# A change to a kernel

A Trainium2 kernel in raw Bass. Each change is traced through the code before it is run; then its result is given, and at the end why.

## The inputs

The reference program's inputs, by name, type and shape:

~~~text
x: float32 [4, 256, 256]
ctx_2048: float32 [4, 256, 256]
L0_xattn_Wi: float32 [768, 16]
L0_xattn_bi: float32 [16]
L0_xattn_Wf: float32 [768, 16]
L0_xattn_bf: float32 [16]
L0_xattn_ln_scale: float32 [256]
L0_ffn_Wr: float32 [256, 32]
L0_ffn_Wg: float32 [32, 256, 176]
L0_ffn_Wu: float32 [32, 256, 176]
L0_ffn_Wd: float32 [32, 176, 256]
L0_ffn_Wsg: float32 [256, 704]
L0_ffn_Wsu: float32 [256, 704]
L0_ffn_Wsd: float32 [704, 256]
L0_ffn_Wse: float32 [256, 1]
~~~

## The kernel

This version passes the check below. Parts that the changes do not touch are left out, as marked.

~~~python
import concourse.bass as bass
from concourse import mybir
from contextlib import ExitStack
ALU = mybir.AluOpType
ACT = mybir.ActivationFunctionType
AX = mybir.AxisListType
F32 = mybir.dt.float32
F32R = mybir.dt.float32r
BF16 = mybir.dt.bfloat16
U32 = mybir.dt.uint32
I32 = mybir.dt.int32
P = 128
NEG = -1.0e30
def xattn_moe_kernel(nc: bass.Bass, x, ctx, Wi, bi, Wf, bf, ln_scale, Wr, Wg, Wu, Wd, Wsg, Wsu, Wsd, Wse, out):
    B, S, H = x.shape
    NH = Wi.shape[1]
    DH = H // NH
    NE, _, F = Wg.shape
    FS = Wsg.shape[1]
    TOPK = 4
    CAP = 32
    TB = S // P
    NT = B * TB
    KC = H // P
    HC = NH // KC
    GH = 4
    NG = NH // GH
    UB = TB * NG
    NU = B * UB
    HP = 32
    FCH = [(c, min(P, FS - c)) for c in range(0, FS, P)]
    NF = len(FCH)
    EG = P // CAP
    NJ = NE // EG
    FK = F // 2
    RC = NE + 2
    XW = H + NE
    LAST = NU + 12
    assert (B, S, H, NH, NE, F) == (4, 256, 256, 16, 32, 176) and TB == KC == 2 and DH == 16
    rows = nc.dram_tensor("routed_rows", (NT * P, XW), F32, kind="Internal").ap()
    with ExitStack() as es:
        at = [16512]
        def place(name, shape, dt, where=None):
            size = 2 if dt == BF16 else 4
            for n in shape[1:]:
                size *= n
            size = -(-size // 32) * 32
            if where is None:
                where = at[0]
                at[0] += size
            assert where + size <= 229344, (name, where + size)
            return nc.alloc_sbuf_tensor_at(name, shape, dt, offset=where)
        def sem(name):
            return es.enter_context(nc.semaphore(name))
# ... lines 55 to 69 left out
        th = place("th", [P, 2, S], F32)
        s1 = place("s1", [P, 2, S], F32)
        hf = place("hf", [P, 2, S], F32)
        h_hi = place("h_hi", [P, 3, S], F32R)
        h_lo = place("h_lo", [P, 3, S], F32R)
        ident = place("ident", [P, P], F32)
# ... lines 76 to 80 left out
        ones_b = place("ones_b", [P, P], BF16)
        slot_no = place("slot_no", [P, CAP], BF16)
        expert_no = place("expert_no", [P, NE], F32)
# ... lines 84 to 93 left out
        i8f = place("i8f", [P, TB, 8], F32)
        eq4 = place("eq4", [P, NE, TOPK], F32)
        sel = place("sel", [P, TB, NE], F32)
        sel_b = place("sel_b", [P, TB, NE], BF16)
        nmax = place("nmax", [P, TB], F32)
        ex = place("ex", [P, TB, NE], F32)
        ssum = place("ssum", [P, TB], F32)
        rsum = place("rsum", [P, TB], F32)
        gate = place("gate", [P, NT], F32)
        sofar = place("sofar", [P, NE], F32)
        sofar_b = place("sofar_b", [P, TB, NE], BF16)
        vt = place("vt", [P, TB, NE], F32)
        vb = place("vb", [P, TB, NE], BF16)
        idxf = place("idxf", [P, NJ, 2], F32)
# ... lines 108 to 113 left out
        at[0] = slot0_at + 4 * (EG * 2 * KC * F + EG * 2 * H)
# ... lines 115 to 154 left out
        att_end = at[0]
        up_bytes, down_bytes = 4 * EG * 2 * KC * F, 4 * EG * 2 * H
        slots_at = [slot0_at] + [att_at + n * (up_bytes + down_bytes) for n in range(3)] + [wu_hi_at]
        NS = len(slots_at)
        we_up = [place(f"we_up{n}", [P, EG, 2, KC, F], F32, a) for n, a in enumerate(slots_at)]
        we_dn = [place(f"we_dn{n}", [P, EG, 2, H], F32, a + up_bytes) for n, a in enumerate(slots_at)]
        at[0] = att_at + 3 * (up_bytes + down_bytes)
        NX = 4
        back = place("back", [P, 2, NT * P], F32R)
        xe = place("xe", [P, NX, XW], F32)
        xeT = place("xeT", [P, 2, KC, P], F32)
# ... lines 166 to 168 left out
        ehT = place("ehT", [FK, 2, P], F32)
        y_hi = place("y_hi", [P, 2, H], F32R)
        y_lo = place("y_lo", [P, 2, H], F32R)
        assert at[0] <= 229344, at[0]
        print("END", att_end, at[0])
        bank = [es.enter_context(nc.psum_tensor(f"bank{n}", [P, 512], F32)) for n in range(8)]
        qk_ps, arg_ps, pv_ps, ht_ps, up_ps, down_ps, misc_ps = bank[0:2], bank[2], bank[3], bank[4], bank[5], bank[6], bank[7]
        acc_ps, eup_ps, back_ps, edn_ps = bank[0:4], bank[4], bank[5], bank[6]
# ... lines 177 to 202 left out
        def unit(n):
            b, u = divmod(n, UB)
            i, g = divmod(u, NG)
            return b, i, g, g // (NG // KC), g % (NG // KC)
        def tok(b, i):
            return slice(b * S + i * P, b * S + (i + 1) * P)
        up_steps = {(b + 1) * UB + 5 + f + (2 if b == B - 2 and f >= NF // 2 else 0): (b, f) for b in range(B) for f in range(NF)}
        def ffn_at(n, lag):
            return up_steps.get(n - lag)
        def after_batch(n, u):
            b = (n - u) // UB - 1
            return b if (n - u) % UB == 0 and 0 <= b < B else None
        @block.sync
        def _(sp):
            def load_batch(b):
                sp.dma_start(x_sb[:, TB * b:TB * b + TB, :], x[b].rearrange("(i p) h -> p i h", p=P)).then_inc(x_in[b], 16)
                sp.dma_start(ctx_sb[:, TB * b:TB * b + TB, :], ctx[b].rearrange("(i p) h -> p i h", p=P)).then_inc(ctx_in[b], 16)
            load_batch(0)
            sp.wait_ge(s["pads_zero"], 3)
            with nc.allow_non_contiguous_dma(reason="rows of 16 gates"):
# ... lines 223 to 226 left out
                for b in range(B):
                    sp.dma_start(bias[32 * b:32 * b + NH, 0:1], bi.rearrange("(h a) -> h a", a=1)).then_inc(bias_in, 16)
                    sp.dma_start(bias[32 * b:32 * b + NH, 1:2], bf.rearrange("(h a) -> h a", a=1)).then_inc(bias_in, 16)
                sp.dma_start(wr_raw[:, :, 0:NE], Wr.rearrange("(k p) e -> p k e", p=P)).then_inc(wr_in, 16)
                sp.dma_start(wr_raw[:, :, NE:NE + 1], Wse.rearrange("(k p) e -> p k e", p=P)).then_inc(wr_in, 16)
            sp.dma_start(ln_bc[:, :], ln_scale.rearrange("(a h) -> a h", a=1).broadcast_to([P, H])).then_inc(ln_in, 16)
# ... lines 233 to 238 left out
            def load_arg_l(b):
                sp.dma_start(arg_l[0:3 * NH, b, :], a_part[32 * b:32 * b + NH, :, :]).then_inc(argl_in[b], 16)
            def load_arg_r(b, c):
                if b > 0:
                    sp.wait_ge(s["arg_ready"], UB * (b - 1) + NG + (NG // KC) * (c + 1))
                for part in range(3):
                    sp.dma_start(arg_r[48 + part:49 + part, c, :, :], m_part[32 * b + HC * c:32 * b + HC * c + HC, part, :]).then_inc(argr_in[c], 16)
            def load_slot(j):
                n = j % NS
                sp.dma_start(we_up[n][:, :, 0, :, :], Wg[EG * j:EG * j + EG].rearrange("e (p k) f -> p e k f", k=KC)).then_inc(slot_in[n], 16)
                sp.dma_start(we_up[n][:, :, 1, :, :], Wu[EG * j:EG * j + EG].rearrange("e (p k) f -> p e k f", k=KC)).then_inc(slot_in[n], 16)
                sp.dma_start(we_dn[n][0:FK, :, :, :], Wd[EG * j:EG * j + EG].rearrange("e (p k) h -> p e k h", k=2)).then_inc(slot_in[n], 16)
# ... lines 251 to 278 left out
        def _(pool):
            count = [0]
            def link(ins):
                count[0] += 1
                ins.then_inc(s["pool_chain"], 1)
                pool.wait_ge(s["pool_chain"], count[0])
            def band(view, op, base, pattern, mult, fill=1.0):
                return pool.affine_select(out=view, in_=view, compare_op=op, fill=fill, base=base, pattern=pattern, channel_multiplier=mult)
# ... lines 287 to 306 left out
            def weigh_values(b, c):
                pool.wait_ge(s["vaug_ready"], b + 1)
                if b == 0 and c == 0:
                    pool.wait_ge(s["wtnm_ready"], 2)
                if b > 0:
                    pool.wait_ge(s["st_ready"], KC * (b - 1) + c + 1)
                w = wtnm[:, 0, 32 * b + HC * c:32 * b + HC * c + HC].unsqueeze(2).broadcast_to([P, HC, HP])
                pool.tensor_tensor(wv[:, c, :, :], vaug[:, b % 2, 0, HC * c:HC * c + HC, :], w, ALU.mult).then_inc(s["wv_ready"], 1)
# ... lines 315 to 349 left out
                    pool.tensor_tensor(h_lo[0:w, m % 3, :], hf[0:w, m % 2, :], h_hi[0:w, m % 3, :].bitcast(F32), ALU.subtract).then_inc(s["hlo_ready"], 1)
# ... lines 351 to 353 left out
            for j in range(NJ):
                if j == 0:
                    pool.wait_ge(s["pv_done"], NU)
                    pool.wait_ge(s["ht_ready"], NT)
                    pool.wait_ge(s["norm1"], NT)
                    pool.wait_ge(s["x_new"], NT)
                if j >= NX:
                    pool.wait_ge(s["xet_ready"], j - NX + 1)
                    pool.wait_ge(s["wslot_ready"], j - NX + 1)
                pool.indirect_dma_start(xe[:, j % NX, :], None, rows[:, :], bass.IndirectOffsetOnAxis(ap=idx[:, j:j + 1], axis=0)).then_inc(xe_in[j % NX], 16)
        @block.scalar
        def _(act):
            count = [0]
            def link(ins):
                count[0] += 1
                ins.then_inc(s["act_chain"], 1)
                act.wait_ge(s["act_chain"], count[0])
            def build_qbd(m):
                b, c = divmod(m, KC)
                if m >= 2:
                    act.wait_ge(s["qk_ready"], UB * (b - 1) + NG + (NG // KC) * (c + 1))
                for h in range(HC):
                    ins = act.activation(qbd[:, c, h, :], qT[:, c, b * S:(b + 1) * S], ACT.Copy, scale=row_head[:, h // GH, h % GH:h % GH + 1])
                ins.then_inc(s["qbd_ready"], 1)
            def weight_hi(m):
                if m == 0:
                    act.wait_ge(wr_in, 32)
                elif m == 1:
                    act.wait_ge(stage_in, 64)
                raw, hi, lo = weight_parts[m]
                act.activation(hi, raw, ACT.Copy).then_inc(s["weight_hi"], 1)
            act.wait_ge(s["rows_made"], 1)
            act.activation(arg_r[0:3 * NH, :, :, :].rearrange("p c h s -> p (c h) s"),
                           head_rows[0:3 * NH, :, :].rearrange("p c h -> p (c h)").unsqueeze(2).broadcast_to([3 * NH, NH, S]), ACT.Copy).then_inc(s["selector_ready"], 1)
            for n in range(2 * B):
                b = n // 2
                act.wait_ge(s["tposed"], n + 1)
                dst = (ctxT if n % 2 == 0 else qT)[:, :, b * S:(b + 1) * S]
                act.activation(dst, bank[n % 4][:, :].rearrange("p (c t) -> p c t", c=KC), ACT.Copy).then_inc(s["t_evac"], 1)
            act.wait_ge(s["t_evac"], 2)
            act.wait_ge(s["heads_made"], 2)
            build_qbd(0)
            build_qbd(1)
            act.wait_ge(s["gates_ln_in"], 1)
            act.activation(nm[:, :], g1[:, :], ACT.Exp, scale=-1.0).then_inc(s["gates_e"], 1)
            act.wait_ge(s["gates_e"], 1)
            act.activation(nm[:, :], nm[:, :], ACT.Ln, bias=1.0).then_inc(s["gates_l"], 1)
            act.wait_ge(s["a_ready"], 1)
            act.activation(wfac[:, :], aa[:, 0:P], ACT.Exp, bias=negA0[:, :]).then_inc(s["fac_ready"], 1)
            act.activation(rfac[:, :], mm_[:, P:S], ACT.Exp, scale=-1.0, bias=mm_[:, P - 1:P]).then_inc(s["fac_ready"], 1)
            act.activation(nm[:, :], nm[:, :], ACT.Exp, scale=-1.0).then_inc(s["fac_ready"], 1)
            act.wait_ge(s["fact_ready"], 1)
            act.activation(wtnm[:, 1:3, :], ht_ps[:, P:3 * P].rearrange("p (a t) -> p a t", a=2), ACT.Copy, bias=1e-6).then_inc(s["wtnm_ready"], 1)
            act.activation(wtnm[:, 0, :], ht_ps[:, 0:P], ACT.Copy).then_inc(s["wtnm_ready"], 1)
            for n in range(LAST + 1):
                if n < NU:
                    act.wait_ge(s["arg_ready"], n + 1)
                    if n >= 2:
                        act.wait_ge(s["c_ready"], n - 1)
                    act.activation(dd[:, n % 2, :, :], arg_ps[:, :].rearrange("p (h t) -> p h t", h=GH), ACT.Exp).then_inc(s["d_ready"], 1)
                if n < len(weight_parts):
                    weight_hi(n)
                b, u = divmod(n, UB)
                if b + 1 < B and u in (5, 7):
                    if b == 0 and u == 5:
                        act.wait_ge(s["t_evac"], 2 * B)
                    build_qbd(KC * (b + 1) + (u - 5) // 2)
                bf_ = ffn_at(n, 1)
                if bf_:
                    b, f = bf_
                    m = NF * b + f
                    w = FCH[f][1]
                    act.wait_ge(s["h_ready"], m + 1)
                    if m >= 3:
                        act.wait_ge(s["downf_done"], m - 2)
                    act.activation(h_hi[0:w, m % 3, :], hf[0:w, m % 2, :], ACT.Copy).then_inc(s["hhi_ready"], 1)
                if n >= 4 and n % 4 == 0 and n // 4 - 1 < NT:
                    k = n // 4 - 1
                    act.wait_ge(s["pv_done"], 4 * k + 4)
                    if k >= 2:
                        act.wait_ge(s["ht_ready"], k - 1)
                    act.activation(hT[:, k % 2, :, :], pv_ps[:, :].rearrange("p (g t) -> p g t", g=NG), ACT.Copy).then_inc(s["pv_evac"], 1)
                b = after_batch(n, 4)
                if b is not None:
                    act.wait_ge(s["x2t_ready"], b + 1)
                    if b >= 2:
                        act.wait_ge(s["up_ready"], NF * (b - 1))
                        act.wait_ge(s["logits_ready"], b - 1)
                    act.activation(x2t_hi[:, b % 2, :, :], misc_ps[:, :].rearrange("p (c t) -> p c t", c=KC), ACT.Copy).then_inc(s["x2hi_ready"], 1)
                b = after_batch(n, 6)
                if b is not None:
                    act.wait_ge(s["nmax_ready"], b + 1)
                    for i in range(TB):
                        act.activation(ex[:, i, :], lg[:, i, 0:NE], ACT.Exp, bias=nmax[:, i:i + 1]).then_inc(s["ex_ready"], 1)
                    act.activation(gate[:, TB * b:TB * b + TB], lg[:, :, NE], ACT.Tanh, scale=0.5).then_inc(s["gate_th"], 1)
                b = after_batch(n, 7)
                if b is not None:
                    act.wait_ge(s["rw_ready"], b + 1)
                    act.dma_start(rows[b * S:(b + 1) * S, :].rearrange("(i p) w -> p i w", p=P), x2w[:, b % 2, :, :]).then_inc(rows_out[b], 16)
                bf_ = ffn_at(n, 0)
                if bf_:
# ... lines 455 to 457 left out
                    act.wait_ge(s["up_ready"], m + 1)
                    if m >= 2:
                        act.wait_ge(s["h_ready"], m - 1)
                    act.activation(th[0:w, m % 2, :], up_ps[0:w, 0:S], ACT.Tanh, scale=0.5).then_inc(s["th_ready"], 1)
            for j in range(-1, NJ):
                if j + 1 < NJ:
                    act.wait_ge(s["xet_ready"], j + 2)
                    act.activation(xeT[:, (j + 1) % 2, :, :], misc_ps[:, 0:KC * P].rearrange("p (c t) -> p c t", c=KC), ACT.Copy).then_inc(s["xet_evac"], 1)
                    act.wait_ge(s["eup_ready"], j + 2)
                    if j >= 0:
                        act.wait_ge(s["eh_ready"], j + 1)
                    act.activation(eth[:, :], eup_ps[:, 0:F], ACT.Tanh, scale=0.5).then_inc(s["eth_ready"], 1)
                    act.wait_ge(s["back_ready"], j + 2)
                    if j >= 1:
                        act.wait_ge(s["comb_done"], j)
                    act.activation(back[:, (j + 1) % 2, :], back_ps[:, :].bitcast(BF16), ACT.Copy).then_inc(s["back_evac"], 1)
                    act.wait_ge(s["edn_ready"], j + 2)
                    act.wait_ge(s["wslot_ready"], j + 2)
                    if j >= 1:
                        act.wait_ge(s["comb_done"], j)
                    act.activation(y_hi[:, (j + 1) % 2, :], edn_ps[:, 0:H], ACT.Copy, scale=wslot[:, j + 1:j + 2]).then_inc(s["yhi_ready"], 1)
        @block.tensor
        def _(pe):
# ... lines 481 to 526 left out
            for n in range(LAST + 1):
                if n < NU:
# ... lines 529 to 535 left out
                    if n == 0:
                        pe.wait_ge(s["t_evac"], 2 * B)
                    pe.matmul(arg_ps[:, :], arg_l[:, b, i * P:(i + 1) * P], arg_r[:, c, GH * r:GH * r + GH, i * P:(i + 1) * P], start=True, stop=False)
                    pe.matmul(arg_ps[:, :], ident_b[:, :], causal[:, :].unsqueeze(1).broadcast_to([P, GH, P]), start=False, stop=True).then_inc(s["arg_ready"], 1)
                    if i == 0 and r == 0:
                        pe.wait_ge(s["qbd_ready"], KC * b + c + 1)
                    if n >= 2:
                        pe.wait_ge(s["c_ready"], n - 1)
                    pe.matmul(qk_ps[n % 2][:, :], ctxT[:, c, tok(b, i)], qbd[:, c, GH * r:GH * r + GH, i * P:(i + 1) * P],
                              start=True, stop=True).then_inc(s["qk_ready"], 1)
                if 1 <= n <= NU:
                    values(n - 1)
# ... lines 548 to 590 left out
                if b is not None:
                    pe.wait_ge(s["sel_ready"], b + 1)
                    if b == 0:
                        pe.wait_ge(s["routing_ready"], 1)
                    for i in range(TB):
                        pe.matmul(misc_ps[:, NE * i:NE * i + NE], ones_b[:, :], sofar_b[:, i, :], start=True, stop=False)
                        last = pe.matmul(misc_ps[:, NE * i:NE * i + NE], before_b[:, :], sel_b[:, i, :], start=False, stop=True)
                    last.then_inc(s["excl_ready"], 1)
                b = after_batch(n, 8)
# ... lines 600 to 607 left out
                if bf_:
# ... lines 609 to 613 left out
                    if f == 0:
                        pe.wait_ge(s["x2lo_ready"], b + 1)
                        pe.wait_ge(s["state_ready"], min(KC * (b + 2), KC * B))
                    if m >= 1:
                        pe.wait_ge(s["h_ready"], m)
                    for gu in range(2):
                        for k in range(KC):
                            for q, (ws, xs) in enumerate(((wu_hi, x2t_hi), (wu_hi, x2t_lo), (wu_lo, x2t_hi))):
                                last = pe.matmul(up_ps[0:w, gu * S:(gu + 1) * S], ws[:, k, gu, f0:f0 + w], xs[:, b % 2, k, :],
                                                 start=(k == 0 and q == 0), stop=(k == KC - 1 and q == 2))
                    last.then_inc(s["up_ready"], 1)
                bf_ = ffn_at(n, 2)
                if bf_:
                    b, f = bf_
                    m = NF * b + f
                    w = FCH[f][1]
                    pe.wait_ge(s["hlo_ready"], m + 1)
                    if f == 0 and b > 0:
                        pe.wait_ge(s["base_ready"], b)
# ... lines 633 to 637 left out
            def rows_T(j):
                pe.wait_ge(xe_in[j % NX], 16 * (j // NX + 1))
                if j == 0:
                    pe.wait_ge(s["idx_added"], B)
                else:
                    pe.wait_ge(s["eht_evac"], j)
                xv = xe[:, j % NX, 0:H].rearrange("p (m k) -> p k m", k=KC)
                for k in range(KC):
                    last = pe.transpose(misc_ps[:, k * P:(k + 1) * P], xv[:, k, :], ident[:, :])
                last.then_inc(s["xet_ready"], 1)
            def back_T(j):
                if j == 0:
                    pe.wait_ge(s["h_ready"], NF * B)
                else:
                    pe.wait_ge(s["back_evac"], j)
                for t in range(NT):
                    pk = pick[:, t, P * j:P * (j + 1)]
                    last = pe.transpose(back_ps[:, :].bitcast(BF16)[:, t * P:(t + 1) * P], pk, ident_b[:, :])
                last.then_inc(s["back_ready"], 1)
            def expert_up(j):
                pe.wait_ge(s["xet_evac"], j + 1)
                pe.wait_ge(slot_in[j % NS], 48 * (j // NS + 1))
                if j == 0:
                    pe.wait_ge(s["norm1"], NT)
                else:
                    pe.wait_ge(s["eh_ready"], j)
                for k in range(KC):
                    for e in range(EG):
                        last = pe.matmul(eup_ps[32 * e:32 * e + 32, 0:2 * F], xeT[:, j % 2, k, 32 * e:32 * e + 32], we_up[j % NS][:, e, :, k, :],
                                         start=(k == 0), stop=(k == KC - 1), skip_group_check=True)
                last.then_inc(s["eup_ready"], 1)
            def hidden_T(j):
                pe.wait_ge(s["eh_ready"], j + 1)
                ev = eh[:, :].rearrange("p (m k) -> p k m", k=2)
                for k in range(2):
                    last = pe.transpose(misc_ps[0:FK, k * P:(k + 1) * P], ev[:, k, :], ident[:, :])
                last.then_inc(s["eht_ready"], 1)
            def expert_down(j):
                pe.wait_ge(s["eht_evac"], j + 1)
                if j == 0:
                    pe.wait_ge(s["base_ready"], B)
                else:
                    pe.wait_ge(s["ylo_ready"], j)
                for k in range(2):
                    for e in range(EG):
                        last = pe.matmul(edn_ps[32 * e:32 * e + 32, 0:H], ehT[:, k, 32 * e:32 * e + 32], we_dn[j % NS][0:FK, e, k, :],
                                         start=(k == 0), stop=(k == 1), skip_group_check=True)
                last.then_inc(s["edn_ready"], 1)
            def combine(j):
                pe.wait_ge(s["back_evac"], j + 1)
                pe.wait_ge(s["ylo_ready"], j + 1)
                if j == 0:
                    pe.wait_ge(s["pv_evac"], NT)
                for t in range(NT):
                    for q, ys in enumerate((y_hi, y_lo)):
                        last = pe.matmul(acc_ps[t // 2][:, (t % 2) * H:(t % 2 + 1) * H], back[:, j % 2, t * P:(t + 1) * P], ys[:, j % 2, :],
                                         start=(j == 0 and q == 0 and t % 2 == 0), stop=(j == NJ - 1 and q == 1), skip_group_check=True)
                    if j == NJ - 1 and t % 2 == 1:
                        last.then_inc(s["acc_ready"], 1)
                if j < NJ - 1:
                    last.then_inc(s["comb_done"], 1)
            for j in range(-1, NJ):
                if j + 1 < NJ:
                    rows_T(j + 1)
                    back_T(j + 1)
                    expert_up(j + 1)
                if j >= 0:
                    combine(j)
                if j + 1 < NJ:
                    hidden_T(j + 1)
                    expert_down(j + 1)
        @block.vector
        def _(dve):
            count = [0]
            def link(ins):
                count[0] += 1
                ins.then_inc(s["dve_chain"], 1)
                dve.wait_ge(s["dve_chain"], count[0])
            def head_values(b):
                dve.wait_ge(ctx_in[b], 16)
                cv = ctx_sb[:, TB * b:TB * b + TB, :].rearrange("p i (h d) -> p i h d", d=DH)
                if b > 0:
                    dve.wait_ge(s["vaug_ready"], b)
                link(dve.tensor_reduce(vmean[:, :, :], cv, AX.X, ALU.add))
                link(dve.tensor_scalar(vmean[:, :, :], vmean[:, :, :], 1.0 / DH, None, ALU.mult))
                if b >= 2:
                    dve.wait_ge(s["pv_done"], UB * (b - 1))
                for i in range(TB):
                    ins = dve.tensor_tensor(vaug[:, b % 2, i, :, 0:DH], cv[:, i, :, :], vmean[:, i, :].unsqueeze(2).broadcast_to([P, NH, DH]), ALU.subtract)
                ins.then_inc(s["vaug_ready"], 1)
            dve.memset(gw[:, :, :, :], 0.0).then_inc(s["pads_zero"], 1)
            dve.memset(bias[:, :], 0.0).then_inc(s["pads_zero"], 1)
            dve.memset(wr_raw[:, :, :], 0.0).then_inc(s["pads_zero"], 1)
            dve.memset(arg_l[:, :, :], -1.0).then_inc(s["minus_ready"], 1)
            dve.memset(vaug[:, :, :, :, DH:DH + 1], 1.0)
            dve.memset(vaug[:, :, :, :, DH + 1:HP], 0.0).then_inc(s["vpads_ready"], 1)
            link(dve.memset(sofar[:, :], 0.0))
            link(dve.memset(idxf[:, :, :], 0.0))
            link(dve.memset(aa[:, :], 1.0))
            for step in range(B + 1):
                if step < B:
                    b = step
                    dve.wait_ge(x_in[b], 16)
                    for t in range(TB * b, TB * b + TB):
                        link(dve.bn_stats(stats[:, t, :], x_sb[:, t, :]))
                        ins = dve.bn_aggr(mv[:, t, :], stats[:, t, :])
                    ins.then_inc(s["ln1_stats"], 1)
                if step > 0:
                    b = step - 1
                    dve.wait_ge(s["ln1_rstd"], b + 1)
                    for t in range(TB * b, TB * b + TB):
                        ins = dve.tensor_scalar(qn[:, t, :], x_sb[:, t, :], mv[:, t, 0:1], rstd[:, t:t + 1], ALU.subtract, ALU.mult)
                    ins.then_inc(s["qn_ready"], 1)
            dve.wait_ge(s["ident_ready"], 1)
            dve.tensor_copy(ident_b[:, :], ident[:, :]).then_inc(s["identb_ready"], 1)
# ... lines 753 to 763 left out
            link(dve.tensor_scalar(g2[:, :], misc_ps[:, S:2 * S], bias[:, 1:2], None, ALU.add))
            dve.scalar_tensor_tensor(g1[:, :], g2[:, :], -1.0, g2[:, :], ALU.mult, ALU.max).then_inc(s["gates_ln_in"], 1)
            link(dve.tensor_scalar(cum[:, :], g2[:, :], 0.0, None, ALU.min))
            dve.wait_ge(s["gates_l"], 1)
# ... lines 768 to 771 left out
            link(dve.tensor_scalar(negA0[:, :], mm_[:, P - 1:P], -1.0, None, ALU.mult))
            dve.tensor_tensor(nm[:, :], cum[:, :], mm_[:, :], ALU.add).then_inc(s["a_ready"], 1)
            for src, parts in ((aa, a_part), (mm_, m_part)):
                link(dve.tensor_copy(parts[:, 0, :], src[:, :]))
                link(dve.tensor_tensor(g1[:, :], src[:, :], parts[:, 0, :], ALU.subtract))
                link(dve.tensor_copy(parts[:, 1, :], g1[:, :]))
                link(dve.tensor_tensor(g2[:, :], g1[:, :], parts[:, 1, :], ALU.subtract))
                dve.tensor_copy(parts[:, 2, :], g2[:, :]).then_inc(s["parts_ready"], 1)
            for n in range(LAST + 1):
                if n < NU:
                    dve.wait_ge(s["d_ready"], n + 1)
                    dve.wait_ge(s["qk_ready"], n + 1)
                    if n >= 2:
                        dve.wait_ge(s["pv_done"], n - 1)
                    dve.scalar_tensor_tensor(cc[:, n % 2, :, :].rearrange("p h t -> p (h t)"), qk_ps[n % 2][:, :], float(DH) ** -0.5,
                                             dd[:, n % 2, :, :].rearrange("p h t -> p (h t)"), ALU.mult, ALU.mult).then_inc(s["c_ready"], 1)
                b, u = divmod(n, UB)
                if b < B and u in (3, 4):
                    c = u - 3
                    dve.wait_ge(s["st_ready"], KC * b + c + 1)
                    if b > 0:
                        dve.wait_ge(s["pv_done"], UB * (b - 1) + NG + (NG // KC) * (c + 1))
                    dve.tensor_tensor(state[:, c, :, :].rearrange("p h e -> p (h e)"), up_ps[:, 0:HC * HP], blockmask[:, :, :].rearrange("p h e -> p (h e)"), ALU.mult)
                    dve.tensor_tensor(qr[:, c, :], up_ps[:, HC * HP:HC * HP + P], qT[:, c, tok(b, 1)], ALU.mult).then_inc(s["state_ready"], 1)
                if b >= 1 and b + 1 < B and u == 2:
                    head_values(b + 1)
# ... lines 798 to 825 left out
                if n >= 7 and (n - 7) % 4 == 0 and k < NT:
                    b, i = divmod(k, TB)
                    dve.wait_ge(s["ln2_rstd"], k + 1)
                    if b >= 2:
                        dve.wait_ge(rows_out[b - 2], 16)
                    dve.tensor_scalar(x2w[:, b % 2, i, 0:H], x_sb[:, k, :], mv[:, k, 0:1], rstd[:, k:k + 1], ALU.subtract, ALU.mult).then_inc(s["x2_ready"], 1)
                b = after_batch(n, 4)
                if b is not None:
# ... lines 834 to 837 left out
                if b is not None:
# ... lines 839 to 842 left out
                    for i in range(TB):
                        link(dve.max(m8[:, i, :], lg[:, i, 0:NE]))
                        link(dve.max_index(i8[:, i, :], m8[:, i, :], lg[:, i, 0:NE]))
                    dve.tensor_scalar(nmax[:, :], m8[:, :, 0], -1.0, None, ALU.mult).then_inc(s["nmax_ready"], 1)
                    link(dve.tensor_copy(i8f[:, :, :], i8[:, :, :]))
                    for i in range(TB):
                        link(dve.tensor_tensor(eq4[:, :, :], expert_no[:, :].unsqueeze(2).broadcast_to([P, NE, TOPK]),
                                               i8f[:, i, 0:TOPK].unsqueeze(1).broadcast_to([P, NE, TOPK]), ALU.is_equal))
                        link(dve.tensor_reduce(sel[:, i, :], eq4[:, :, :], AX.X, ALU.add))
                        dve.tensor_copy(sel_b[:, i, :], sel[:, i, :])
                        link(dve.tensor_copy(sofar_b[:, i, :], sofar[:, :]))
                        ins = dve.tensor_tensor(sofar[:, :], sofar[:, :], sel[:, i, :], ALU.add)
                        if i < TB - 1:
                            link(ins)
                    ins.then_inc(s["sel_ready"], 1)
                    dve.wait_ge(s["sel_ready"], b + 1)
                b = after_batch(n, 6)
                if b is not None:
                    dve.wait_ge(s["ex_ready"], TB * (b + 1))
                    for i in range(TB):
                        link(dve.scalar_tensor_tensor(ex[:, i, :], ex[:, i, :], 1.0, sel[:, i, :], ALU.mult, ALU.mult, accum_out=ssum[:, i:i + 1]))
                    link(dve.reciprocal(rsum[:, :], ssum[:, :]))
                    for i in range(TB):
                        ins = dve.tensor_scalar(x2w[:, b % 2, i, H:XW], ex[:, i, :], rsum[:, i:i + 1], None, ALU.mult)
                    ins.then_inc(s["rw_ready"], 1)
                    dve.wait_ge(s["gate_th"], b + 1)
                    link(dve.tensor_scalar(gate[:, TB * b:TB * b + TB], gate[:, TB * b:TB * b + TB], 0.5, 0.5, ALU.mult, ALU.add))
                b = after_batch(n, 7)
                if b is not None:
# ... lines 872 to 875 left out
                    for i in range(TB):
                        ins = dve.tensor_tensor(pick[:, TB * b + i, :].rearrange("p (e c) -> p e c", c=CAP), vb[:, i, :].unsqueeze(2).broadcast_to([P, NE, CAP]),
                                                slot_no[:, :].unsqueeze(1).broadcast_to([P, NE, CAP]), ALU.is_equal)
                    ins.then_inc(s["pick_ready"], 1)
                b = after_batch(n, 9)
                if b is not None:
                    dve.wait_ge(s["idx_ready"], b + 1)
                    dve.tensor_tensor(idxf[:, :, :].rearrange("p j a -> p (j a)"), misc_ps[:, 0:2 * NJ], idxf[:, :, :].rearrange("p j a -> p (j a)"), ALU.add).then_inc(s["idx_added"], 1)
                    if b == B - 1:
                        dve.wait_ge(s["idx_added"], B)
                        dve.tensor_tensor(idx[:, :], idxf[:, :, 0], idxf[:, :, 1], ALU.add).then_inc(s["idx_int"], 1)
                bf_ = ffn_at(n, 0)
                if bf_:
                    b, f = bf_
                    m = NF * b + f
                    w = FCH[f][1]
                    dve.wait_ge(s["th_ready"], m + 1)
                    link(dve.scalar_tensor_tensor(s1[0:w, m % 2, :], th[0:w, m % 2, :], 1.0, up_ps[0:w, 0:S], ALU.add, ALU.mult))
                    if m >= 2:
                        dve.wait_ge(s["hlo_ready"], m - 1)
                    dve.scalar_tensor_tensor(hf[0:w, m % 2, :], s1[0:w, m % 2, :], 0.5, up_ps[0:w, S:2 * S], ALU.mult, ALU.mult).then_inc(s["h_ready"], 1)
                bf_ = ffn_at(n, 2)
                if bf_ and bf_[1] == NF - 1:
                    b = bf_[0]
                    dve.wait_ge(s["downf_done"], NF * (b + 1))
                    for i in range(TB):
                        t = TB * b + i
                        ins = dve.scalar_tensor_tensor(x_sb[:, t, :], down_ps[:, i * H:(i + 1) * H], gate[:, t:t + 1], x_sb[:, t, :], ALU.mult, ALU.add)
                    ins.then_inc(s["base_ready"], 1)
            for j in range(NJ):
                dve.wait_ge(xe_in[j % NX], 16 * (j // NX + 1))
                link(dve.tensor_tensor(w4[:, j, :], xe[:, j % NX, H + EG * j:H + EG * j + EG], own_expert[:, j, :], ALU.mult))
                dve.tensor_reduce(wslot[:, j:j + 1], w4[:, j, :], AX.X, ALU.add).then_inc(s["wslot_ready"], 1)
                dve.wait_ge(s["eth_ready"], j + 1)
                link(dve.scalar_tensor_tensor(es1[:, :], eth[:, :], 1.0, eup_ps[:, 0:F], ALU.add, ALU.mult))
                if j > 0:
                    dve.wait_ge(s["eht_ready"], j)
                dve.scalar_tensor_tensor(eh[:, :], es1[:, :], 0.5, eup_ps[:, F:2 * F], ALU.mult, ALU.mult).then_inc(s["eh_ready"], 1)
                dve.wait_ge(s["eht_ready"], j + 1)
                if j > 0:
                    dve.wait_ge(s["edn_ready"], j)
                dve.tensor_copy(ehT[:, :, :].rearrange("p k t -> p (k t)"), misc_ps[0:FK, 0:2 * P]).then_inc(s["eht_evac"], 1)
                dve.wait_ge(s["yhi_ready"], j + 1)
                dve.scalar_tensor_tensor(y_lo[:, j % 2, :], edn_ps[:, 0:H], wslot[:, j:j + 1], y_hi[:, j % 2, :].bitcast(F32), ALU.mult, ALU.subtract).then_inc(s["ylo_ready"], 1)
            for q in range(4):
                dve.wait_ge(s["acc_ready"], q + 1)
                xv = x_sb[:, TB * q:TB * q + TB, :].rearrange("p i h -> p (i h)")
                dve.tensor_tensor(xv, acc_ps[q][:, :], xv, ALU.add).then_inc(s["final_ready"], 1)
_INS = ['x', 'ctx_2048', 'L0_xattn_Wi', 'L0_xattn_bi', 'L0_xattn_Wf', 'L0_xattn_bf', 'L0_xattn_ln_scale', 'L0_ffn_Wr', 'L0_ffn_Wg',
        'L0_ffn_Wu', 'L0_ffn_Wd', 'L0_ffn_Wsg', 'L0_ffn_Wsu', 'L0_ffn_Wsd', 'L0_ffn_Wse']
_OUTS = [((4, 256, 256), 'float32')]
def kernel(**inputs):
# ... lines 928 to 933 left out
    for name in _INS:
        a = _np.ascontiguousarray(inputs[name])
        arrays[f"in_{name}_dram"] = a
        args.append(nc.dram_tensor(f"in_{name}_dram", a.shape, _mybir.dt.from_np(a.dtype), kind="ExternalInput").ap())
    for i, (shape, dtype) in enumerate(_OUTS):
        dt = _mybir.dt.from_np(_np.dtype(dtype))
        args.append(nc.dram_tensor(f"out_{i}_dram", shape, dt, kind="ExternalOutput").ap())
# ... lines 941 to 945 left out
~~~

## The check

Each version is built for the chip and then run in the instruction-level simulator with its race detector on. The run must end, and the outputs must be finite and agree with the reference within bounds. A version can fail by a data race, a semaphore race, a deadlock, NaN or inf, wrong values, a read of memory that it has not written, or a refusal by the build. The simulator fills memory that was never written with NaN and refuses most reads of bytes that still belong to an earlier tile.

## Change 1, to the kernel above

~~~diff
--- before.py
+++ after.py
@@ -100,8 +100,7 @@
         ssum = place("ssum", [P, TB], F32)
         rsum = place("rsum", [P, TB], F32)
         gate = place("gate", [P, NT], F32)
-        sofar = place("sofar", [P, NE], F32)
-        sofar_b = place("sofar_b", [P, TB, NE], BF16)
+        sofar = place("sofar", [P, NT + 1, NE], BF16)
         vt = place("vt", [P, TB, NE], F32)
         vb = place("vb", [P, TB, NE], BF16)
         idxf = place("idxf", [P, NJ, 2], F32)
@@ -209,6 +208,8 @@
         up_steps = {(b + 1) * UB + 5 + f + (2 if b == B - 2 and f >= NF // 2 else 0): (b, f) for b in range(B) for f in range(NF)}
         def ffn_at(n, lag):
             return up_steps.get(n - lag)
+        def up_bank(n, m):
+            return bank[0] if n > NU and m % 2 else up_ps
         def after_batch(n, u):
             b = (n - u) // UB - 1
             return b if (n - u) % UB == 0 and 0 <= b < B else None
@@ -368,11 +369,11 @@
                 count[0] += 1
                 ins.then_inc(s["act_chain"], 1)
                 act.wait_ge(s["act_chain"], count[0])
-            def build_qbd(m):
-                b, c = divmod(m, KC)
-                if m >= 2:
-                    act.wait_ge(s["qk_ready"], UB * (b - 1) + NG + (NG // KC) * (c + 1))
-                for h in range(HC):
+            def build_qbd(b, g):
+                c, r = divmod(g, NG // KC)
+                if b > 0:
+                    act.wait_ge(s["qk_ready"], UB * (b - 1) + NG + g + 1)
+                for h in range(GH * r, GH * r + GH):
                     ins = act.activation(qbd[:, c, h, :], qT[:, c, b * S:(b + 1) * S], ACT.Copy, scale=row_head[:, h // GH, h % GH:h % GH + 1])
                 ins.then_inc(s["qbd_ready"], 1)
             def weight_hi(m):
@@ -392,8 +393,7 @@
                 act.activation(dst, bank[n % 4][:, :].rearrange("p (c t) -> p c t", c=KC), ACT.Copy).then_inc(s["t_evac"], 1)
             act.wait_ge(s["t_evac"], 2)
             act.wait_ge(s["heads_made"], 2)
-            build_qbd(0)
-            build_qbd(1)
+            build_qbd(0, 0)
             act.wait_ge(s["gates_ln_in"], 1)
             act.activation(nm[:, :], g1[:, :], ACT.Exp, scale=-1.0).then_inc(s["gates_e"], 1)
             act.wait_ge(s["gates_e"], 1)
@@ -405,6 +405,8 @@
             act.wait_ge(s["fact_ready"], 1)
             act.activation(wtnm[:, 1:3, :], ht_ps[:, P:3 * P].rearrange("p (a t) -> p a t", a=2), ACT.Copy, bias=1e-6).then_inc(s["wtnm_ready"], 1)
             act.activation(wtnm[:, 0, :], ht_ps[:, 0:P], ACT.Copy).then_inc(s["wtnm_ready"], 1)
+            for g in range(1, NG):
+                build_qbd(0, g)
             for n in range(LAST + 1):
                 if n < NU:
                     act.wait_ge(s["arg_ready"], n + 1)
@@ -413,11 +415,9 @@
                     act.activation(dd[:, n % 2, :, :], arg_ps[:, :].rearrange("p (h t) -> p h t", h=GH), ACT.Exp).then_inc(s["d_ready"], 1)
                 if n < len(weight_parts):
                     weight_hi(n)
-                b, u = divmod(n, UB)
-                if b + 1 < B and u in (5, 7):
-                    if b == 0 and u == 5:
-                        act.wait_ge(s["t_evac"], 2 * B)
-                    build_qbd(KC * (b + 1) + (u - 5) // 2)
+                b, g = divmod(n - 5, UB)
+                if n >= 5 and b + 1 < B and g < NG:
+                    build_qbd(b + 1, g)
                 bf_ = ffn_at(n, 1)
                 if bf_:
                     b, f = bf_
@@ -446,7 +446,7 @@
                     for i in range(TB):
                         act.activation(ex[:, i, :], lg[:, i, 0:NE], ACT.Exp, bias=nmax[:, i:i + 1]).then_inc(s["ex_ready"], 1)
                     act.activation(gate[:, TB * b:TB * b + TB], lg[:, :, NE], ACT.Tanh, scale=0.5).then_inc(s["gate_th"], 1)
-                b = after_batch(n, 7)
+                b = after_batch(n, 8)
                 if b is not None:
                     act.wait_ge(s["rw_ready"], b + 1)
                     act.dma_start(rows[b * S:(b + 1) * S, :].rearrange("(i p) w -> p i w", p=P), x2w[:, b % 2, :, :]).then_inc(rows_out[b], 16)
@@ -458,15 +458,19 @@
                     act.wait_ge(s["up_ready"], m + 1)
                     if m >= 2:
                         act.wait_ge(s["h_ready"], m - 1)
-                    act.activation(th[0:w, m % 2, :], up_ps[0:w, 0:S], ACT.Tanh, scale=0.5).then_inc(s["th_ready"], 1)
+                    act.activation(th[0:w, m % 2, :], up_bank(n, m)[0:w, 0:S], ACT.Tanh, scale=0.5).then_inc(s["th_ready"], 1)
+            def evacuate_rows(j):
+                act.wait_ge(s["xet_ready"], j + 1)
+                act.activation(xeT[:, j % 2, :, :], misc_ps[:, 0:KC * P].rearrange("p (c t) -> p c t", c=KC), ACT.Copy).then_inc(s["xet_evac"], 1)
+            evacuate_rows(0)
             for j in range(-1, NJ):
                 if j + 1 < NJ:
-                    act.wait_ge(s["xet_ready"], j + 2)
-                    act.activation(xeT[:, (j + 1) % 2, :, :], misc_ps[:, 0:KC * P].rearrange("p (c t) -> p c t", c=KC), ACT.Copy).then_inc(s["xet_evac"], 1)
                     act.wait_ge(s["eup_ready"], j + 2)
                     if j >= 0:
                         act.wait_ge(s["eh_ready"], j + 1)
                     act.activation(eth[:, :], eup_ps[:, 0:F], ACT.Tanh, scale=0.5).then_inc(s["eth_ready"], 1)
+                    if j + 2 < NJ:
+                        evacuate_rows(j + 2)
                     act.wait_ge(s["back_ready"], j + 2)
                     if j >= 1:
                         act.wait_ge(s["comb_done"], j)
@@ -537,8 +541,8 @@
                         pe.wait_ge(s["t_evac"], 2 * B)
                     pe.matmul(arg_ps[:, :], arg_l[:, b, i * P:(i + 1) * P], arg_r[:, c, GH * r:GH * r + GH, i * P:(i + 1) * P], start=True, stop=False)
                     pe.matmul(arg_ps[:, :], ident_b[:, :], causal[:, :].unsqueeze(1).broadcast_to([P, GH, P]), start=False, stop=True).then_inc(s["arg_ready"], 1)
-                    if i == 0 and r == 0:
-                        pe.wait_ge(s["qbd_ready"], KC * b + c + 1)
+                    if i == 0:
+                        pe.wait_ge(s["qbd_ready"], NG * b + g + 1)
                     if n >= 2:
                         pe.wait_ge(s["c_ready"], n - 1)
                     pe.matmul(qk_ps[n % 2][:, :], ctxT[:, c, tok(b, i)], qbd[:, c, GH * r:GH * r + GH, i * P:(i + 1) * P],
@@ -593,7 +597,7 @@
                     if b == 0:
                         pe.wait_ge(s["routing_ready"], 1)
                     for i in range(TB):
-                        pe.matmul(misc_ps[:, NE * i:NE * i + NE], ones_b[:, :], sofar_b[:, i, :], start=True, stop=False)
+                        pe.matmul(misc_ps[:, NE * i:NE * i + NE], ones_b[:, :], sofar[:, TB * b + i, :], start=True, stop=False)
                         last = pe.matmul(misc_ps[:, NE * i:NE * i + NE], before_b[:, :], sel_b[:, i, :], start=False, stop=True)
                     last.then_inc(s["excl_ready"], 1)
                 b = after_batch(n, 8)
@@ -614,12 +618,14 @@
                     if f == 0:
                         pe.wait_ge(s["x2lo_ready"], b + 1)
                         pe.wait_ge(s["state_ready"], min(KC * (b + 2), KC * B))
-                    if m >= 1:
+                    if m >= 1 and not (n > NU and (n - 1) in up_steps):
                         pe.wait_ge(s["h_ready"], m)
+                    elif m >= 2:
+                        pe.wait_ge(s["h_ready"], m - 1)
                     for gu in range(2):
                         for k in range(KC):
                             for q, (ws, xs) in enumerate(((wu_hi, x2t_hi), (wu_hi, x2t_lo), (wu_lo, x2t_hi))):
-                                last = pe.matmul(up_ps[0:w, gu * S:(gu + 1) * S], ws[:, k, gu, f0:f0 + w], xs[:, b % 2, k, :],
+                                last = pe.matmul(up_bank(n, m)[0:w, gu * S:(gu + 1) * S], ws[:, k, gu, f0:f0 + w], xs[:, b % 2, k, :],
                                                  start=(k == 0 and q == 0), stop=(k == KC - 1 and q == 2))
                     last.then_inc(s["up_ready"], 1)
                 bf_ = ffn_at(n, 2)
@@ -640,7 +646,7 @@
                 if j == 0:
                     pe.wait_ge(s["idx_added"], B)
                 else:
-                    pe.wait_ge(s["eht_evac"], j)
+                    pe.wait_ge(s["xet_evac"], j)
                 xv = xe[:, j % NX, 0:H].rearrange("p (m k) -> p k m", k=KC)
                 for k in range(KC):
                     last = pe.transpose(misc_ps[:, k * P:(k + 1) * P], xv[:, k, :], ident[:, :])
@@ -668,9 +674,11 @@
                 last.then_inc(s["eup_ready"], 1)
             def hidden_T(j):
                 pe.wait_ge(s["eh_ready"], j + 1)
+                if j > 0:
+                    pe.wait_ge(s["eht_evac"], j)
                 ev = eh[:, :].rearrange("p (m k) -> p k m", k=2)
                 for k in range(2):
-                    last = pe.transpose(misc_ps[0:FK, k * P:(k + 1) * P], ev[:, k, :], ident[:, :])
+                    last = pe.transpose(misc_ps[0:FK, (KC + k) * P:(KC + k + 1) * P], ev[:, k, :], ident[:, :])
                 last.then_inc(s["eht_ready"], 1)
             def expert_down(j):
                 pe.wait_ge(s["eht_evac"], j + 1)
@@ -683,28 +691,34 @@
                         last = pe.matmul(edn_ps[32 * e:32 * e + 32, 0:H], ehT[:, k, 32 * e:32 * e + 32], we_dn[j % NS][0:FK, e, k, :],
                                          start=(k == 0), stop=(k == 1), skip_group_check=True)
                 last.then_inc(s["edn_ready"], 1)
-            def combine(j):
+            def combine(j, tiles):
                 pe.wait_ge(s["back_evac"], j + 1)
                 pe.wait_ge(s["ylo_ready"], j + 1)
                 if j == 0:
                     pe.wait_ge(s["pv_evac"], NT)
-                for t in range(NT):
+                for t in tiles:
                     for q, ys in enumerate((y_hi, y_lo)):
                         last = pe.matmul(acc_ps[t // 2][:, (t % 2) * H:(t % 2 + 1) * H], back[:, j % 2, t * P:(t + 1) * P], ys[:, j % 2, :],
                                          start=(j == 0 and q == 0 and t % 2 == 0), stop=(j == NJ - 1 and q == 1), skip_group_check=True)
                     if j == NJ - 1 and t % 2 == 1:
                         last.then_inc(s["acc_ready"], 1)
-                if j < NJ - 1:
+                if j < NJ - 1 and tiles[-1] == NT - 1:
                     last.then_inc(s["comb_done"], 1)
+            rows_T(0)
+            first = range(0, 5)
             for j in range(-1, NJ):
                 if j + 1 < NJ:
-                    rows_T(j + 1)
+                    expert_up(j + 1)
+                    if j + 2 < NJ:
+                        rows_T(j + 2)
                     back_T(j + 1)
-                    expert_up(j + 1)
                 if j >= 0:
-                    combine(j)
+                    combine(j, first)
                 if j + 1 < NJ:
                     hidden_T(j + 1)
+                if j >= 0:
+                    combine(j, range(first.stop, NT))
+                if j + 1 < NJ:
                     expert_down(j + 1)
         @block.vector
         def _(dve):
@@ -731,7 +745,7 @@
             dve.memset(arg_l[:, :, :], -1.0).then_inc(s["minus_ready"], 1)
             dve.memset(vaug[:, :, :, :, DH:DH + 1], 1.0)
             dve.memset(vaug[:, :, :, :, DH + 1:HP], 0.0).then_inc(s["vpads_ready"], 1)
-            link(dve.memset(sofar[:, :], 0.0))
+            link(dve.memset(sofar[:, 0, :], 0.0))
             link(dve.memset(idxf[:, :, :], 0.0))
             link(dve.memset(aa[:, :], 1.0))
             for step in range(B + 1):
@@ -777,7 +791,19 @@
                 link(dve.tensor_copy(parts[:, 1, :], g1[:, :]))
                 link(dve.tensor_tensor(g2[:, :], g1[:, :], parts[:, 1, :], ALU.subtract))
                 dve.tensor_copy(parts[:, 2, :], g2[:, :]).then_inc(s["parts_ready"], 1)
+            def shared_hidden(n):
+                b, f = ffn_at(n, 0)
+                m = NF * b + f
+                w = FCH[f][1]
+                ps = up_bank(n, m)
+                dve.wait_ge(s["th_ready"], m + 1)
+                link(dve.scalar_tensor_tensor(s1[0:w, m % 2, :], th[0:w, m % 2, :], 1.0, ps[0:w, 0:S], ALU.add, ALU.mult))
+                if m >= 2:
+                    dve.wait_ge(s["hlo_ready"], m - 1)
+                dve.scalar_tensor_tensor(hf[0:w, m % 2, :], s1[0:w, m % 2, :], 0.5, ps[0:w, S:2 * S], ALU.mult, ALU.mult).then_inc(s["h_ready"], 1)
             for n in range(LAST + 1):
+                if n > NU and ffn_at(n, 0):
+                    shared_hidden(n)
                 if n < NU:
                     dve.wait_ge(s["d_ready"], n + 1)
                     dve.wait_ge(s["qk_ready"], n + 1)
@@ -845,18 +871,7 @@
                         link(dve.max_index(i8[:, i, :], m8[:, i, :], lg[:, i, 0:NE]))
                     dve.tensor_scalar(nmax[:, :], m8[:, :, 0], -1.0, None, ALU.mult).then_inc(s["nmax_ready"], 1)
                     link(dve.tensor_copy(i8f[:, :, :], i8[:, :, :]))
-                    for i in range(TB):
-                        link(dve.tensor_tensor(eq4[:, :, :], expert_no[:, :].unsqueeze(2).broadcast_to([P, NE, TOPK]),
-                                               i8f[:, i, 0:TOPK].unsqueeze(1).broadcast_to([P, NE, TOPK]), ALU.is_equal))
-                        link(dve.tensor_reduce(sel[:, i, :], eq4[:, :, :], AX.X, ALU.add))
-                        dve.tensor_copy(sel_b[:, i, :], sel[:, i, :])
-                        link(dve.tensor_copy(sofar_b[:, i, :], sofar[:, :]))
-                        ins = dve.tensor_tensor(sofar[:, :], sofar[:, :], sel[:, i, :], ALU.add)
-                        if i < TB - 1:
-                            link(ins)
-                    ins.then_inc(s["sel_ready"], 1)
-                    dve.wait_ge(s["sel_ready"], b + 1)
-                b = after_batch(n, 6)
+                b = after_batch(n, 7)
                 if b is not None:
                     dve.wait_ge(s["ex_ready"], TB * (b + 1))
                     for i in range(TB):
@@ -884,16 +899,21 @@
                     if b == B - 1:
                         dve.wait_ge(s["idx_added"], B)
                         dve.tensor_tensor(idx[:, :], idxf[:, :, 0], idxf[:, :, 1], ALU.add).then_inc(s["idx_int"], 1)
-                bf_ = ffn_at(n, 0)
-                if bf_:
-                    b, f = bf_
-                    m = NF * b + f
-                    w = FCH[f][1]
-                    dve.wait_ge(s["th_ready"], m + 1)
-                    link(dve.scalar_tensor_tensor(s1[0:w, m % 2, :], th[0:w, m % 2, :], 1.0, up_ps[0:w, 0:S], ALU.add, ALU.mult))
-                    if m >= 2:
-                        dve.wait_ge(s["hlo_ready"], m - 1)
-                    dve.scalar_tensor_tensor(hf[0:w, m % 2, :], s1[0:w, m % 2, :], 0.5, up_ps[0:w, S:2 * S], ALU.mult, ALU.mult).then_inc(s["h_ready"], 1)
+                b = after_batch(n, 6)
+                if b is not None:
+                    for i in range(TB):
+                        link(dve.tensor_tensor(eq4[:, :, :], expert_no[:, :].unsqueeze(2).broadcast_to([P, NE, TOPK]),
+                                               i8f[:, i, 0:TOPK].unsqueeze(1).broadcast_to([P, NE, TOPK]), ALU.is_equal))
+                        link(dve.tensor_reduce(sel[:, i, :], eq4[:, :, :], AX.X, ALU.add))
+                    dve.tensor_copy(sel_b[:, :, :], sel[:, :, :])
+                    for t in range(TB * b, TB * b + TB):
+                        ins = dve.tensor_tensor(sofar[:, t + 1, :], sofar[:, t, :], sel[:, t % TB, :], ALU.add)
+                        if t % TB < TB - 1:
+                            link(ins)
+                    ins.then_inc(s["sel_ready"], 1)
+                    dve.wait_ge(s["sel_ready"], b + 1)
+                if n < NU and ffn_at(n, 0):
+                    shared_hidden(n)
                 bf_ = ffn_at(n, 2)
                 if bf_ and bf_[1] == NF - 1:
                     b = bf_[0]
@@ -914,7 +934,7 @@
                 dve.wait_ge(s["eht_ready"], j + 1)
                 if j > 0:
                     dve.wait_ge(s["edn_ready"], j)
-                dve.tensor_copy(ehT[:, :, :].rearrange("p k t -> p (k t)"), misc_ps[0:FK, 0:2 * P]).then_inc(s["eht_evac"], 1)
+                dve.tensor_copy(ehT[:, :, :].rearrange("p k t -> p (k t)"), misc_ps[0:FK, KC * P:(KC + 2) * P]).then_inc(s["eht_evac"], 1)
                 dve.wait_ge(s["yhi_ready"], j + 1)
                 dve.scalar_tensor_tensor(y_lo[:, j % 2, :], edn_ps[:, 0:H], wslot[:, j:j + 1], y_hi[:, j % 2, :].bitcast(F32), ALU.mult, ALU.subtract).then_inc(s["ylo_ready"], 1)
             for q in range(4):
~~~

### Trace

1. The diff, in its order.
- `sofar` becomes BF16 `[P, NT+1, NE]`, and `sofar_b` goes.
- `up_bank(n, m)` gives `bank[0]` for n > 32 with odd m.
- `build_qbd` works per (b, g), with four `qbd_ready` increments per batch. The `t_evac` wait at 2B goes.
- The row store on ScalarE moves from lag 7 to lag 8.
- ScalarE's th read uses `up_bank`. `evacuate_rows` runs one block ahead.
- PE waits `qbd_ready` per group, reads `sofar[:, TB*b+i]`, and relaxes one `h_ready` wait.
- `rows_T` waits `xet_evac`. `hidden_T` waits `eht_evac` and writes `misc_ps` columns 256:512.
- `combine` is split at tile 5, and the expert loop is reordered.
- DVE: memset of `sofar[:,0]`, `shared_hidden`, selection at lag 6, weights at lag 7, `ehT` read from columns 256:512.

2. `sofar`. Old bytes: 128 + 128. New bytes: 9*32*2 = 576, so 320 more per partition. The total cannot be formed because the placements are partly left out. Slot 0 is memset. Batch b writes slots 2b+1 and 2b+2 from slots 2b and 2b+1, the first add linked, and `sel_ready` follows the second. The last write is slot 8, in range. Counts per partition are at most 8, exact in BF16. The add mixes BF16 and F32 inputs on VectorE, which converts each stream to fp32. No slot is rewritten, so PE's read has no WAR.

3. `qbd`. For b=0, group 0 is built early and groups 1 to 3 before the unit loop. PE at units 0 to 3 waits for 1, 2, 3, 4. For b=1, n=5..8 builds g=0..3 after `qk_ready` 5..8, and PE units 8..11 wait for 5..8. For b=3 the builds are at n=21..24 and PE units 24..27 wait for 13..16. Is `qT` of batch 1 ordered without the removed wait? PE waits `t_evac` 8 before its first `arg_ready`, and ScalarE waits `arg_ready` 1 in the loop, so the order is transitive.

4. Shared FFN banks. The range up to `LAST` = 44 fits NF = 6. Then m=15,16,17 fall at n=34,35,36 and m=18..23 at n=37..42. At n=34, step 33 is absent, so PE waits `h_ready` 15 and writes `bank[0]`. DVE's last read of `qk_ps[0]` (n=30) precedes that increment. At n=35, m=16 writes `up_ps` after `h_ready` 15, which ends m=14. At n=36, m=17 writes `bank[0]` after `h_ready` 16, which ends m=15. At n=42, m=23 waits 22, which ends m=21. `combine(0)` first writes `bank[0]` after `back_T(0)` has waited `h_ready` 24. The alternation holds.

5. Can the tail deadlock? At n=38, DVE runs `shared_hidden(38)` before making `sel_ready` 4. That hidden step needs PE's up matmul of n=38, which stands after PE's `sel_ready` block in the loop body. If that block fires at lag 6, a cycle follows; at lag 7 (n=39) there is none. The line giving the lag is among those left out, so the question stays open and the verdict does not rest on it.

6. Selection and rows otherwise. `i8f` is linked at lag 5 and read at lag 6. `sel` is linked before `sel_b` and before the weights at lag 7. `rw_ready` 4 comes at DVE n=39 and the row store at n=40, within 44. `x2w` for b=3 is rewritten at n=31 after `rows_out[1]`, issued at n=24. These close.

7. `combine` split. Tiles 0..4, then 5..7. Bank 2 starts at t=4, and t=5 adds without start into cleared columns. `comb_done` fires only when `tiles[-1]` is 7. `acc_ready` counts t=1, 3, 5, 7 in order. `hidden_T` in between uses bank 7. Closed.

8. `misc_ps`, bank 7, in the first trip (j=-1). PE issues `rows_T(0)`, `expert_up(0)`, `rows_T(1)`, `back_T(0)`, `hidden_T(0)`. `rows_T(1)` waits `xet_evac` 1 and writes columns 0:256. ScalarE does `evacuate_rows(0)`, eth(0) giving `eth_ready` 1, then `evacuate_rows(1)`, which waits `xet_ready` 2 and reads columns 0:256 of bank 7. DVE, after `eth_ready` 1, makes `eh_ready` 1.

9. Is `hidden_T(0)` ordered with `evacuate_rows(1)`? `hidden_T(0)` waits only `eh_ready` 1 (the `eht_evac` wait is for j > 0). `eh_ready` 1 depends on `eth_ready` 1, which ScalarE gives before `evacuate_rows(1)`. The evacuation's increment is `xet_evac` 2, first waited by PE in `expert_up(1)`, after `hidden_T(0)`. `back_T(0)` waits `h_ready` 24, which says nothing of it. No chain joins the two. The columns are disjoint, 256:512 against 0:256, but both accesses are in one 2 KiB bank, and the output partitions 0:88 share quadrants with the 128-partition read. The Trainium skill's PSUM page states that two engines on one bank and quadrant collide even at disjoint columns, and that the order must be guarded by bank.

10. The same hole in a middle trip (j=2): `hidden_T(3)` waits `eh_ready` 4 and `eht_evac` 3; `combine(2)` waits `back_evac` 3 and `ylo_ready` 3. `evacuate_rows(4)` follows eth(3), and its completion, `xet_evac` 5, is waited only in the next trip. DVE's `ehT` copy of block 3 can also meet that ScalarE read. At j=6 no further rows are fetched, so the last trip is free of it. The older order, with `rows_T(j)` waiting `eht_evac` j and one evacuation before the hidden transposes, kept bank 7 serial.

11. The reverse direction: `rows_T(j+2)` comes after `expert_down(j)` has waited `eht_evac` j+1, so it does not meet the DVE read of block j. The early `expert_up(0)` writes `bank[4]` after `norm1` 8. Whether `eth` shares bytes with a live buffer is not visible in the printed lines.

12. Weighing. The printed lines leave `evacuate_rows(j+2)` and `hidden_T(j+1)` unordered on bank 7, first at j=-1. Values would likely survive in disjoint columns, but a check that counts bank conflicts should report this pair. The deadlock of step 5 would come earlier, but depends on an unseen lag. The expected failure is the bank conflict between TensorE's write and ScalarE's read.

Verdict before the run: it fails with a data race (chance of passing: 27 in 100).

### Result

The version failed with a data race.

~~~text
PsumBankConflict: PSUM bank conflict (core 0): Activation READ(bank7) and the earlier PE WRITE(bank7) both use PSUM bank 7, partitions 0-31, and nothing orders them: the earlier instruction is PE instruction #953 and engine Activation is only synchronized with PE instructions through #943.
Prior Instruction I-2254 :  PE Matmult out=[dt.float32@bank7_set+384:[[512, 88], [1, 128]]] in=[dt.float32@ident_67_set:[[128, 128], [1, 128]], dt.float32@eh_157_set+1:[[176, 128], [2, 88]]] start_tensor_calc=True stop_tensor_calc=True is_transpose=True tile_size=(128, 128) tile_position=(0, 0)  update:S[eht_ready]++1
Current Instruction I-910 : ACT Activation wait:S[xet_ready]>=2 out=[dt.float32@xeT_154_set+256:[[512, 128], [1, 256]]] in=[dt.float32@bank7_set:[[512, 128], [1, 256]], 0, 1, 0] func=ActivationFunctionType.Copy  update:S[xet_evac]++1
~~~

## Trying a fix

Step 9 found this fault: PE #953 is `hidden_T(0)`, writing bank 7 from column 384; Activation I-910 is `evacuate_rows(1)`, synchronized with PE only through #943. `hidden_T(j)` must wait for `xet_evac` j+2, capped at NJ, which also orders step 10's DVE read.

~~~diff
--- before.py
+++ after.py
@@ -674,4 +674,5 @@
                 last.then_inc(s["eup_ready"], 1)
             def hidden_T(j):
+                pe.wait_ge(s["xet_evac"], min(j + 2, NJ))
                 pe.wait_ge(s["eh_ready"], j + 1)
                 if j > 0:
~~~

The row evacuation of block j+1 now ends before PE writes the hidden transpose of block j, and DVE's copy follows that through `eht_ready`. No cycle arises: `rows_T(j + 1)` stands before `hidden_T(j)`, and ScalarE evacuates straight after `eth` of block j. The cap covers the last block. The next evacuation follows `eht_evac` through PE. The remaining risk is a second fault behind the first, such as a buffer placed in left-out lines. Chance of passing: 88 in 100.

The patched version passed the check.

The run confirms that the patched version meets the check; it was not run on a chip. The patch cures the fault. It gives up the overlap of `evacuate_rows(j+1)` with `hidden_T(j)`, and the second part of `combine(j-1)` queues behind it. "must wait" is too strong: `evacuate_rows(j+1)` could instead wait for `eht_evac` j+1, a variant no run tested. The wait also covers DVE's copy, which no run tested alone.

## Why change 1 failed

The rule comes from the message and the Trainium skill's PSUM page: two engines may not touch one bank and quadrant together, even at disjoint columns. Before the change `expert_up(j)` waited `xet_evac` j+1 ahead of `hidden_T(j)`, and `rows_T(j+1)` waited `eht_evac` j+1.

On a chip the page reports error 1004 and wrong data in colliding reads, so a run in which the two accesses overlap could show both (not run).

The trace in hindsight. Steps 8 and 9 decided it and hold. Step 10's middle-trip and DVE variants follow from the code but are not in the message; the added wait covers both. Step 12's remark that "Values would likely survive in disjoint columns" was a guess about values that no run shows, and the PSUM page measures wrong data for colliding reads.

Step 5 rested on an unprinted lag. The patched version keeps those lines and its run ended, so no deadlock occurs there. Step 6's lag 5 for `i8f` and its x2w rewrite at n = 31 also used unprinted definitions.

The pass leaves the FFN bank alternation, the `sofar` slots, the `qbd` counts and the split `combine` without a reported fault. The `eht_evac` j wait that the change put into `hidden_T` is redundant, because `expert_down(j-1)` has already waited for it on PE; the patched version still has it.

To carry over. When a change moves a PSUM evacuation one block ahead and gives two producers separate columns of one bank, check that the evacuation and the other producer's write are ordered, in either direction, wherever they share a quadrant of that bank, since column separation does not replace that order.
